# Carrying the tail's pair pipeline across steps with a third buffer set, sharing a PSUM bank with the histogram, and reordering the layer-norm prologue

A Trainium2 kernel in raw Bass, reviewed for correctness before it was run.

## The reference

~~~python
import numpy as np
import jax
import jax.numpy as jnp
def _softmax(x, axis=-1):
    return jax.nn.softmax(x, axis=axis)
def _gelu(x):
    return jax.nn.gelu(x, approximate=True)
def _silu(x):
    return jax.nn.silu(x)
def _sigmoid(x):
    return jax.nn.sigmoid(x)
def _layernorm(x, axis=-1, eps=1e-05):
    m = jnp.mean(x, axis=axis, keepdims=True)
    v = jnp.var(x, axis=axis, keepdims=True)
    return (x - m) / jnp.sqrt(v + eps)
def _scatter_add(tgt, idx, src, axis=0):
    return tgt.at[idx].add(src)
def _segment_sum(src, seg, n):
    return jax.ops.segment_sum(src, seg, n)
kernel_name = 'mk_gnn_preln_d1_gnn_r16_14283c'
def setup_inputs(seed: int=0):
    np.random.seed(seed)
    _w = jnp.asarray
    def _rec_inputs():
        import jax
        import jax.numpy as jnp
        _gk = jax.random.key(seed)
        x = -0.000202 + 1 * jax.random.normal(jax.random.fold_in(_gk, 1), (6250, 128), jnp.float32)
        src = jax.random.randint(jax.random.fold_in(_gk, 2), (200000,), 0, 6250, jnp.int32)
        dst = jnp.minimum((6250 * jax.random.uniform(jax.random.fold_in(_gk, 3), (200000,)) ** 2.0).astype(jnp.int32), 99999)
        _o = jnp.argsort(dst, stable=True)
        src = src[_o]
        dst = dst[_o]
        return (x, src, dst)
    x, src, dst = _rec_inputs()
    def _L0_gnn_setup():
        import jax, jax.numpy as jnp
        import numpy as np
        N = 3125
        E = 50000
        DIN = 128
        H = 256
        DOUT = 128
        NEG_SLOPE = 0.01
        def _lin(key, din, dout):
            return jax.random.normal(key, (din, dout), jnp.float32) * (1.0 / np.sqrt(din))
        def _sage_conv(x, src, dst, Wl, bl, Wr):
            agg = jax.ops.segment_max(x[src], dst, num_segments=x.shape[0])
            agg = jnp.where(jnp.isfinite(agg), agg, 0.0)
            return agg @ Wl + bl + x @ Wr
        key = jax.random.key(seed)
        ks = jax.random.split(key, 10)
        return {'x': jax.random.normal(ks[0], (N, DIN), jnp.float32), 'edge_index': jax.random.randint(ks[1], (2, E), 0, N, dtype=jnp.int64), 'Wl1': _lin(ks[2], DIN, H), 'bl1': jnp.zeros((H,), jnp.float32), 'Wr1': _lin(ks[3], DIN, H), 'Wl2': _lin(ks[4], H, H), 'bl2': jnp.zeros((H,), jnp.float32), 'Wr2': _lin(ks[5], H, H), 'Wl3': _lin(ks[6], H, DOUT), 'bl3': jnp.zeros((DOUT,), jnp.float32), 'Wr3': _lin(ks[7], H, DOUT)}
    _L0_gnn_all = _L0_gnn_setup()
    _L0_gnn_in = {k: v for k, v in _L0_gnn_all.items() if k in ('Wl1', 'bl1', 'Wr1', 'Wl2', 'bl2', 'Wr2', 'Wl3', 'bl3', 'Wr3')}
    del _L0_gnn_all
    return {'x': x, 'src': src, 'dst': dst, 'L0_gnn_Wl1': _L0_gnn_in['Wl1'], 'L0_gnn_bl1': _L0_gnn_in['bl1'], 'L0_gnn_Wr1': _L0_gnn_in['Wr1'], 'L0_gnn_Wl2': _L0_gnn_in['Wl2'], 'L0_gnn_bl2': _L0_gnn_in['bl2'], 'L0_gnn_Wr2': _L0_gnn_in['Wr2'], 'L0_gnn_Wl3': _L0_gnn_in['Wl3'], 'L0_gnn_bl3': _L0_gnn_in['bl3'], 'L0_gnn_Wr3': _L0_gnn_in['Wr3']}
def reference(x, src, dst, L0_gnn_Wl1, L0_gnn_bl1, L0_gnn_Wr1, L0_gnn_Wl2, L0_gnn_bl2, L0_gnn_Wr2, L0_gnn_Wl3, L0_gnn_bl3, L0_gnn_Wr3):
    import jax
    import jax.numpy as jnp
    def _L0_gnn_ref(x, edge_index, Wl1, bl1, Wr1, Wl2, bl2, Wr2, Wl3, bl3, Wr3):
        import jax, jax.numpy as jnp
        import numpy as np
        N = 3125
        E = 50000
        DIN = 128
        H = 256
        DOUT = 128
        NEG_SLOPE = 0.01
        def _lin(key, din, dout):
            return jax.random.normal(key, (din, dout), jnp.float32) * (1.0 / np.sqrt(din))
        def _sage_conv(x, src, dst, Wl, bl, Wr):
            agg = jax.ops.segment_max(x[src], dst, num_segments=x.shape[0])
            agg = jnp.where(jnp.isfinite(agg), agg, 0.0)
            return agg @ Wl + bl + x @ Wr
        src, dst = (edge_index[0], edge_index[1])
        h = jax.nn.leaky_relu(_sage_conv(x, src, dst, Wl1, bl1, Wr1), NEG_SLOPE)
        h = jax.nn.leaky_relu(_sage_conv(h, src, dst, Wl2, bl2, Wr2), NEG_SLOPE)
        h = jax.nn.leaky_relu(_sage_conv(h, src, dst, Wl3, bl3, Wr3), NEG_SLOPE)
        return h
    edge_index = jnp.stack([src, dst])
    h = jnp.maximum(_layernorm(x, axis=-1), 0.0)
    x = x + _L0_gnn_ref(h, edge_index, L0_gnn_Wl1, L0_gnn_bl1, L0_gnn_Wr1, L0_gnn_Wl2, L0_gnn_bl2, L0_gnn_Wr2, L0_gnn_Wl3, L0_gnn_bl3, L0_gnn_Wr3)
    return x
_drawn_inputs = setup_inputs
def setup_inputs(seed=0):
    import zlib
    import numpy as np
    out = dict(_drawn_inputs(seed))
    spreads = {'L0_gnn_bl1': (0.0, 0.27), 'L0_gnn_bl2': (0.0, 0.1), 'L0_gnn_bl3': (0.0, 0.285)}
    factors = {}
    for name, (base, spread) in spreads.items():
        noise = np.random.default_rng([zlib.crc32(name.encode()), seed]).standard_normal(out[name].shape)
        drawn = base * np.exp(spread * noise) if base else spread * noise
        out[name] = jnp.asarray(drawn.astype(out[name].dtype))
    for name, factor in factors.items():
        out[name] = (out[name] * factor).astype(out[name].dtype)
    return out
~~~

## The kernel before

This version passed the check below.

Parts that the change does not touch are left out, as marked.

~~~python
from contextlib import ExitStack
import concourse.bass as bass
from concourse import mybir
ALU = mybir.AluOpType
ACT = mybir.ActivationFunctionType
AXIS = mybir.AxisListType
F32 = mybir.dt.float32
BF16 = mybir.dt.bfloat16
I32 = mybir.dt.int32
U32 = mybir.dt.uint32
P = 128
LANE_BITS = 7
BLOCKS = 9
BLOCK_COLS = 6
RING_COLS = BLOCKS * BLOCK_COLS
TAIL_TILES = 10
TAIL_PAIRS = TAIL_TILES // 2
SHARES = (0, 4, TAIL_TILES)
BUFFERS = (0, 1, 0, 1, 0)
ACT_TILES = 8
DMA = 16
LOWEST = -3.4028234663852886e38
TOP_EXPONENT = 0x7F000000
SLOPE = 0.01
EPS = 1e-5
NO_NODE = 1 << 20
def gnn_program(nc, x, src, dst, weights, out):
    NODES, F_IN = x.shape
    COLS = src.shape[1]
    TILES = NODES // P
    STEPS = COLS // RING_COLS
    TAIL_STEPS = TILES // TAIL_TILES
    PAIRS = TILES // 2
    assert COLS % RING_COLS == 0 and TILES % TAIL_TILES == 0
    assert PAIRS <= STEPS
    shapes = [wl.shape for wl, _, _ in weights]
    F_MAX = max(max(s) for s in shapes)
    KC_MAX = F_MAX // P
    LOG_ROWS = P * COLS + 1
    SCANS_STEP = RING_COLS + 1
    SCANS = STEPS * SCANS_STEP
    STAGED = STEPS * BLOCKS + BLOCKS
    tables = [nc.dram_tensor(f"features_{l}", (NODES, s[0]), F32).ap() for l, s in enumerate(shapes)]
    widths = sorted({s[0] for s in shapes})
    logs = {w: nc.dram_tensor(f"running_max_log_{w}", (LOG_ROWS, w), F32).ap() for w in widths}
    with ExitStack() as ctx:
        def sb(name, shape, dt=F32):
            return ctx.enter_context(nc.sbuf_tensor(name, shape, dt))
        def ps(name, shape, dt=F32):
            return ctx.enter_context(nc.psum_tensor(name, shape, dt))
        def sem(name):
            return ctx.enter_context(nc.semaphore(name))
# ... lines 53 to 56 left out
        HOT = P + TILES
        HOT_WORDS = RING_COLS * HOT // 2
# ... lines 59 to 81 left out
        ones = sb("ones", [P, P])
        prev_last = sb("prev_last", [P, 1], I32)
        cols = sb("cols", [P, 8])
        patch_row = sb("patch_row", [P, 1], I32)
        diag = sb("diag", [P, 2, P])
        join_row = sb("join_row", [P, 2, P])
        stats = sb("stats", [P, TAIL_TILES, 6])
        mean_var = sb("mean_var", [P, TILES, 2])
        std = sb("std", [P, TILES])
        rstd = sb("rstd", [P, TILES])
        shift = sb("shift", [P, TILES])
        eps = sb("eps", [P, 1])
        unsorted = sb("unsorted", [P, 1], I32)
        count = sb("count", [P, TILES])
        total = sb("total", [P, TILES])
        zeros = sb("zeros", [P, 2 * F_MAX])
        empty_row = sb("empty_row", [1, F_MAX])
        no_hot = sb("no_hot", [P, HOT], BF16)
        upto = sb("upto", [P, TILES])
        ends = sb("ends", [P, TILES])
        zero_tiles = sb("zero_tiles", [P, TILES])
        h_in = [sb(f"h_in{b}", [P, F_MAX]) for b in range(2)]
        h_turned = [sb(f"h_turned{b}", [P, KC_MAX, P]) for b in range(2)]
        agg = [sb(f"agg{b}", [P, 2 * F_MAX]) for b in range(2)]
        finite = [sb(f"finite{b}", [P, 2 * F_MAX], I32) for b in range(2)]
        z_sum = [sb(f"z_sum{b}", [P, 2 * F_MAX]) for b in range(2)]
        h_out = [sb(f"h_out{k}", [P, 2 * F_MAX]) for k in range(TAIL_PAIRS)]
        carry = sb("carry", [P, F_MAX])
        carry_scan = sb("carry_scan", [P, KC_MAX, P])
        incoming = sb("incoming", [P, KC_MAX, P])
        patch = sb("patch", [P, F_MAX])
        hist_ps = ps("hist_ps", [P, 512])
        turn_ps = [ps(f"turn_ps{b}", [P, 512]) for b in range(2)]
        mm_ps = [ps(f"mm_ps{b}", [P, 512]) for b in range(2)]
        carry_ps = ps("carry_ps", [P, 512])
        back_ps = ps("back_ps", [P, 512])
        x_loaded = [sem(f"x_loaded{s}") for s in range(TAIL_STEPS)]
        edges_loaded, weights_loaded = sem("edges_loaded"), sem("weights_loaded")
        iota_done, const_done, prep_done = sem("iota_done"), sem("const_done"), sem("prep_done")
        stats_done, var_done, std_done, norm_ready = (
            sem("stats_done"), sem("var_done"), sem("std_done"), sem("norm_ready"))
        h0_scaled, h0_rest_done = sem("h0_scaled"), sem("h0_rest_done")
        h0_done, h0_stored, empty_stored = sem("h0_done"), sem("h0_stored"), sem("empty_stored")
        join_diag, join_spread = sem("join_diag"), sem("join_spread")
        index_staged, gathers_open = sem("index_staged"), sem("gathers_open")
        landed = [sem(f"landed{b}") for b in range(BLOCKS)]
        scan_done = sem("scan_done")
        logged = [sem(f"logged{b}") for b in range(BLOCKS)]
        hot_ready, hot_used = sem("hot_ready"), [sem(f"hot_used{b}") for b in range(BLOCKS)]
        count_ready, count_spread, ends_step = sem("count_ready"), sem("count_spread"), sem("ends_step")
        in_loaded = [sem(f"in_loaded{b}") for b in range(2)]
        in_turned, in_copied, own_mm, own_done = (
# ... lines 134 to 137 left out
        end_staged = sem("end_staged")
        end_landed = [sem(f"end_landed{k}") for k in range(TAIL_TILES)]
        agg_turned, mask_done, guard_open, agg_done = (
            sem("agg_turned"), sem("mask_done"), sem("guard_open"), sem("agg_done"))
# ... lines 142 to 146 left out
        BINS = NODES + 1
        SLOTS = BINS + P
        next_row = nc.dram_tensor("sort_next_row", (SLOTS, 1), F32).ap()
        sorted_src = nc.dram_tensor("sorted_src", (P * COLS, 1), I32).ap()
        sorted_dst = nc.dram_tensor("sorted_dst", (P * COLS, 1), I32).ap()
# ... lines 152 to 165 left out
        LAYERS = len(shapes)
        CONSTS = 15
        PREP = 14
        ENDS = 7
        N_WEIGHTS = 3 * LAYERS * DMA
        PER_OUT = TAIL_STEPS * DMA
        def log_block(l, step, b):
            w = shapes[l][0]
            body = logs[w][0:P * COLS, :].rearrange("(p c) f -> p (c f)", p=P)
            return body[:, bass.ds((step * BLOCKS + b) * (BLOCK_COLS * w), BLOCK_COLS * w)]
        block = ctx.enter_context(nc.Block())
        @block.gpsimd
        def _(pool):
            pool.iota(lane_i[:, :], [[1, P]], base=0, channel_multiplier=0).then_inc(iota_done, 1)
            pool.iota(part_i[:, 0:1], [[0, 1]], base=0, channel_multiplier=1).then_inc(iota_done, 1)
            pool.iota(part_i[:, 1:2], [[0, 1]], base=0, channel_multiplier=COLS).then_inc(iota_done, 1)
            def sort_group(g, place):
                n = g + COLS if place else g
                pool.wait_ge(sort_free, n + 1)
# ... lines 185 to 202 left out
                if place:
                    for what, to in ((s_int[:, 1:2], sorted_src), (s_int[:, 0:1], sorted_dst)):
                        pool.indirect_dma_start(to, bass.IndirectOffsetOnAxis(
                            ap=s_int[:, 4:5].bitcast(U32), axis=0), what, None).then_inc(sort_put, DMA)
                pool.wait_ge(sort_put, g * (3 * DMA) + DMA * (COLS + 3) if place else g * DMA + DMA)
                pool.sem_inc(sort_open, 1)
            pool.wait_ge(unsorted_known, 1)
# ... lines 210 to 230 left out
            for l, (w, _n) in enumerate(shapes):
                if l == 0:
                    pool.wait_ge(h0_stored, DMA * TAIL_STEPS)
                else:
                    for b in range(TAIL_PAIRS):
                        pool.wait_ge(h_stored[b], PER_OUT * l)
                def gather(i, first):
                    for b in range(BLOCKS):
                        pool.wait_ge(index_staged, i * BLOCKS + (STAGED * l + b + 1))
# ... lines 240 to 267 left out
                with pool.Fori(0, TAIL_STEPS) as i:
                    for k in range(TAIL_TILES):
                        h = int(k >= SHARES[1])
                        if k in SHARES:
                            pool.wait_ge(end_staged, i * 2 + (2 * (TAIL_STEPS + 1) * l + h + 1))
                            pool.sem_inc(gathers_open, 1)
                        pool.indirect_dma_start(
                            ring[:, k * w:(k + 1) * w], None, logs[w],
                            bass.IndirectOffsetOnAxis(
                                ap=end_stage[h][:, k - SHARES[h]:k - SHARES[h] + 1].bitcast(U32), axis=0),
                        ).then_inc(end_landed[k], DMA)
        @block.vector
        def _(dve):
            dve.memset(ones[:, :], 1.0).then_inc(const_done, 1)
            dve.memset(eps[:, :], EPS).then_inc(const_done, 1)
            dve.memset(zero_tiles[:, :], 0.0).then_inc(const_done, 1)
            dve.memset(src_t[:, COLS:COLS + RING_COLS], 0).then_inc(const_done, 1)
            dve.memset(end_row[:, TILES:TILES + TAIL_TILES], 0).then_inc(const_done, 1)
            dve.memset(incoming[:, :, :], LOWEST).then_inc(const_done, 1)
            dve.memset(carry[:, :], 0.0).then_inc(scan_done, 1)
            dve.memset(empty_row[:, :], LOWEST).then_inc(const_done, 1)
            dve.memset(no_hot[:, :], 0.0).then_inc(const_done, 1)
            dve.memset(zeros[:, :], 0.0).then_inc(const_done, 1)
            dve.memset(prev_last[0:1, :], -1).then_inc(const_done, 1)
            dve.wait_ge(iota_done, 3)
            dve.tensor_copy(lane[:, :], lane_i[:, :]).then_inc(const_done, 1)
            dve.tensor_copy(lane_bf[:, :], lane_i[:, :]).then_inc(const_done, 1)
            dve.tensor_copy(part[:, :], part_i[:, :]).then_inc(const_done, 1)
            dve.wait_ge(const_done, 13)
            dve.tensor_scalar(ident[:, :], lane[:, :], part[:, 0:1], None, ALU.is_equal).then_inc(const_done, 1)
            dve.tensor_scalar(upper[:, :], lane[:, :], part[:, 0:1], None, ALU.is_ge).then_inc(const_done, 1)
            def statistics(s):
                dve.wait_ge(x_loaded[s], DMA)
                if s:
                    dve.wait_ge(var_done, TAIL_TILES * s)
                for k in range(TAIL_TILES):
                    dve.bn_stats(stats[:, k, :], x_all[:, s * TAIL_TILES + k, :]).then_inc(stats_done, 1)
                dve.wait_ge(stats_done, TAIL_TILES * (s + 1))
                for k in range(TAIL_TILES):
                    dve.bn_aggr(mean_var[:, s * TAIL_TILES + k, :], stats[:, k, :]).then_inc(var_done, 1)
            def normalise(s):
                t = slice(s * TAIL_TILES, (s + 1) * TAIL_TILES)
                dve.wait_ge(std_done, s + 1)
                dve.reciprocal(rstd[:, t], std[:, t]).then_inc(norm_ready, 1)
                dve.wait_ge(norm_ready, 2 * s + 1)
                dve.scalar_tensor_tensor(out=shift[:, t], in0=mean_var[:, t, 0], scalar=-1.0,
                                         in1=rstd[:, t], op0=ALU.mult, op1=ALU.mult).then_inc(norm_ready, 1)
                own_share = slice(s * TAIL_TILES + ACT_TILES, (s + 1) * TAIL_TILES)
                dve.wait_ge(norm_ready, 2 * s + 2)
                for k in range(own_share.start, own_share.stop):
                    dve.tensor_scalar(h0_all[:, k, :], x_all[:, k, :], rstd[:, k:k + 1], shift[:, k:k + 1],
                                      ALU.mult, ALU.add).then_inc(h0_scaled, 1)
                dve.wait_ge(h0_scaled, (TAIL_TILES - ACT_TILES) * (s + 1))
                dve.tensor_scalar(h0_all[:, own_share, :], h0_all[:, own_share, :], 0.0, None,
                                  ALU.max).then_inc(h0_rest_done, 1)
            for s in range(TAIL_STEPS):
                statistics(s)
                if s:
                    normalise(s - 1)
            normalise(TAIL_STEPS - 1)
            dve.wait_ge(edges_loaded, 3 * DMA)
            dve.tensor_tensor(restart[:, 1:COLS], dst_t[:, 1:COLS], dst_t[:, 0:COLS - 1],
                              ALU.is_lt).then_inc(order_checked, 1)
            dve.tensor_tensor(restart[:, 0:1], dst_t[:, 0:1], prev_last[:, :], ALU.is_lt).then_inc(order_checked, 1)
            dve.wait_ge(order_checked, 2)
            dve.tensor_reduce(cols[:, 5:6], restart[:, :], AXIS.X, ALU.add).then_inc(order_checked, 1)
            def sort_group(g, place):
                n = g + COLS if place else g
                done = 5
                dve.wait_ge(sort_loaded, n * (3 * DMA) + 3 * DMA)
                dve.tensor_scalar(s_key_row, s_dst_row, float(NODES), None, ALU.min).then_inc(sort_v, 1)
                dve.tensor_scalar(s_f[:, 0:1], s_int[:, 0:1], float(NODES), None, ALU.min).then_inc(sort_v, 1)
                dve.wait_ge(sort_v, n * done + 2)
                dve.tensor_copy(s_int[:, 2:3], s_f[:, 0:1]).then_inc(sort_keyed, 1)
                dve.tensor_scalar(s_equal, s_key_row, s_f[:, 0:1], None, ALU.is_equal).then_inc(sort_v, 1)
                dve.wait_ge(sort_v, n * done + 3)
                dve.scalar_tensor_tensor(out=s_prior, in0=lane[:, :], scalar=part[:, 0:1], in1=s_equal,
                                         op0=ALU.is_lt, op1=ALU.mult).then_inc(sort_v, 1)
                dve.tensor_reduce(s_f[:, 3:4], s_equal, AXIS.X, ALU.add).then_inc(sort_v, 1)
                dve.wait_ge(sort_v, n * done + 5)
                dve.tensor_reduce(s_f[:, 2:3], s_prior, AXIS.X, ALU.add).then_inc(sort_w, 1)
                dve.wait_ge(sort_w, n * 4 + 1)
# ... lines 350 to 361 left out
                dve.tensor_tensor(s_int[:, 3:4], s_f[:, 7:8], s_f[:, 6:7], ALU.add).then_inc(sort_placed, 1)
                dve.wait_ge(sort_put, g * (3 * DMA) + DMA * (COLS + 3) if place else g * DMA + DMA)
                dve.sem_inc(sort_free, 1)
            dve.wait_ge(order_summed, 1)
            dve.tensor_copy(unsorted[:, :], back_ps[:, 0:1]).then_inc(unsorted_known, 1)
            dve.wait_ge(unsorted_known, 1)
            with dve.If(dve.value_load(unsorted[0:1, 0:1], min_val=0, max_val=1 << 24)):
                dve.wait_ge(h0_stored, DMA * TAIL_STEPS)
                dve.memset(bin_counts, 0.0).then_inc(sort_bins, 1)
                dve.wait_ge(sort_done, DMA)
# ... lines 372 to 382 left out
                dve.wait_ge(sort_done, 6 * DMA)
            def stage_first_step():
                for b in range(BLOCKS):
                    dve.tensor_copy(index_stage[:, b, :], src_t[:, b * BLOCK_COLS:(b + 1) * BLOCK_COLS]
# ... lines 387 to 390 left out
            dve.wait_ge(prep_done, 1)
            dve.tensor_copy(dst_lane[:, :], restart[:, :].bitcast(I32)).then_inc(prep_done, 1)
            dve.wait_ge(prep_done, 2)
            dve.tensor_scalar(restart[:, :].bitcast(I32), dst_t[:, :], LANE_BITS, None,
                              ALU.arith_shift_right).then_inc(prep_done, 1)
            dve.wait_ge(prep_done, 3)
            dve.tensor_copy(dst_tile[:, :], restart[:, :].bitcast(I32)).then_inc(prep_done, 1)
            dve.tensor_copy(cols[:, 0:1], dst_t[:, 0:1]).then_inc(prep_done, 1)
            dve.wait_ge(prep_done, 5)
# ... lines 400 to 418 left out
            for l, (w, n) in enumerate(shapes):
                kc = w // P
                dve.wait_ge(const_done, CONSTS)
                if l:
                    dve.wait_ge(index_staged, STAGED * l)
                if l:
                    stage_first_step()
                with dve.Fori(0, STEPS) as i:
                    for b in range(BLOCKS):
# ... lines 428 to 435 left out
                        for u in range(BLOCK_COLS):
# ... lines 437 to 440 left out
                            dve.scalar_tensor_tensor(
                                out=here, in0=before, scalar=restart[:, bass.ds(i * RING_COLS + c, 1)],
                                in1=here, op0=ALU.add, op1=ALU.max).then_inc(scan_done, 1)
                            if l == 0:
                                dve.tensor_scalar(hot[:, c, 0:P], lane_bf[:, :],
# ... lines 446 to 453 left out
                if l == 0:
                    dve.wait_ge(count_ready, 1)
                    dve.tensor_copy(count[:, :], hist_ps[:, 0:TILES]).then_inc(ends_step, 1)
                    dve.wait_ge(count_spread, 1)
                    dve.tensor_copy(total[:, :], hist_ps[:, TILES:2 * TILES]).then_inc(ends_step, 1)
                    dve.wait_ge(ends_step, 2)
                    dve.tensor_tensor_scan(upto[:, :], total[:, :], zero_tiles[:, :], 0.0,
                                           ALU.add, ALU.add).then_inc(ends_step, 1)
                    dve.wait_ge(ends_step, 3)
                    dve.tensor_tensor(total[:, :], upto[:, :], total[:, :], ALU.subtract).then_inc(ends_step, 1)
                    dve.wait_ge(ends_step, 4)
                    dve.scalar_tensor_tensor(out=ends[:, :], in0=hist_ps[:, 0:TILES],
                                             scalar=-float(1 + P * COLS), in1=total[:, :],
                                             op0=ALU.add, op1=ALU.add).then_inc(ends_step, 1)
                    dve.wait_ge(ends_step, 5)
                    dve.scalar_tensor_tensor(out=upto[:, :], in0=count[:, :], scalar=0.0,
                                             in1=ends[:, :], op0=ALU.is_gt, op1=ALU.mult).then_inc(ends_step, 1)
                    dve.wait_ge(ends_step, 6)
                    dve.tensor_scalar(end_row[:, 0:TILES], upto[:, :], float(P * COLS), None,
                                      ALU.add).then_inc(ends_step, 1)
                dve.wait_ge(carry_turned, l + 1)
                dve.wait_ge(join_diag, 3)
                for c in range(kc):
                    dve.tensor_tensor_scan(carry_scan[:, c, :], join_row[:, 1, :],
                                           carry_ps[:, c * P:(c + 1) * P], 0.0,
                                           ALU.add, ALU.max).then_inc(join_step, 1)
                for c in range(kc):
                    before = sum(s[0] for s in shapes[:l]) // P
                    dve.wait_ge(join_step, before + c + 1)
                    dve.tensor_tensor(incoming[:, c, 1:P], carry_scan[:, c, 0:P - 1],
                                      join_row[:, 0, 1:P], ALU.add).then_inc(incoming_ready, 1)
                dve.wait_ge(incoming_turned, l + 1)
                dve.wait_ge(patch_landed, DMA * (l + 1))
                dve.tensor_tensor(patch[:, 0:w], patch[:, 0:w], back_ps[:, 0:w], ALU.max).then_inc(patched, 1)
                def stage_ends(h, tile):
                    at = tile + SHARES[h]
                    size = SHARES[h + 1] - SHARES[h]
                    dve.tensor_copy(end_stage[h][:, :], end_row[:, bass.ds(at, size)]).then_inc(end_staged, 1)
                def mask(i, q):
                    dve.wait_ge(agg_turned, i * TAIL_PAIRS + (PAIRS * l + q + 1))
                    dve.tensor_scalar(finite[BUFFERS[q]][:, 0:2 * w], turn_ps[BUFFERS[q]][:, 0:2 * w].bitcast(I32),
                                      TOP_EXPONENT, TOP_EXPONENT, ALU.bitwise_and, ALU.bitwise_xor
                                      ).then_inc(mask_done, 1)
                def guard(i, q):
                    b = BUFFERS[q]
                    dve.wait_ge(mask_done, i * TAIL_PAIRS + (PAIRS * l + q + 1))
                    dve.wait_ge(agg_zeroed, i * TAIL_PAIRS + (PAIRS * l + max(q, 1) + 1))
                    dve.sem_inc(guard_open, 1)
                    dve.copy_predicated(agg[b][:, 0:2 * w], finite[b][:, 0:2 * w], turn_ps[b][:, 0:2 * w]
                                        ).then_inc(agg_done, 1)
                def add_own(i, q):
                    dve.wait_ge(z_ready, i * TAIL_PAIRS + (PAIRS * l + q + 1))
                    dve.tensor_tensor(z_sum[BUFFERS[q]][:, 0:2 * n], mm_ps[BUFFERS[q]][:, 0:2 * n],
                                      own[:, bass.ds(i * (TAIL_TILES * n) + q * (2 * n), 2 * n)],
                                      ALU.add).then_inc(sum_done, 1)
                def finish(i, q, first):
                    if not first:
                        dve.wait_ge(h_stored[q], i * DMA + PER_OUT * l)
                    dve.wait_ge(sum_done, i * TAIL_PAIRS + (PAIRS * l + q + 1))
                    made = dve.scalar_tensor_tensor(out=h_out[q][:, 0:2 * n], in0=z_sum[BUFFERS[q]][:, 0:2 * n],
                                                    scalar=SLOPE, in1=z_sum[BUFFERS[q]][:, 0:2 * n],
                                                    op0=ALU.mult, op1=ALU.max)
                    if l < LAYERS - 1:
                        made.then_inc(h_done, 1)
                    else:
                        made.then_inc(act_done, 1)
                        dve.wait_ge(act_done, i * TAIL_PAIRS + (q + 1))
                        dve.tensor_tensor(h_out[q][:, 0:2 * n], h_out[q][:, 0:2 * n],
                                          own[:, bass.ds(i * (TAIL_TILES * n) + (TILES * n + q * 2 * n), 2 * n)],
                                          ALU.add).then_inc(h_done, 1)
                dve.wait_ge(ends_step, ENDS)
                if l:
                    dve.wait_ge(end_staged, 2 * (TAIL_STEPS + 1) * l)
                stage_ends(0, 0)
                stage_ends(1, 0)
                dve.wait_ge(own_done, TILES * (l + 1))
                if l == LAYERS - 1:
                    dve.wait_ge(residual_loaded, DMA)
                def tail(i, first):
                    for q in range(TAIL_PAIRS):
                        mask(i, q)
                        if 2 * q + 2 in SHARES:
                            dve.wait_ge(ends_step, ENDS)
                            stage_ends(SHARES.index(2 * q + 2) - 1, i * TAIL_TILES + TAIL_TILES)
                        if q:
                            add_own(i, q - 1)
                        guard(i, q)
                        if q:
                            finish(i, q - 1, first)
                    add_own(i, TAIL_PAIRS - 1)
                    finish(i, TAIL_PAIRS - 1, first)
                if l == 0:
                    tail(0, True)
                with dve.Fori(1 if l == 0 else 0, TAIL_STEPS) as i:
                    tail(i, False)
        @block.tensor
        def _(pe):
            for b in range(BLOCKS):
                pe.sem_inc(hot_used[b], 1)
            pe.wait_ge(order_checked, 3)
            pe.matmul(back_ps[:, 0:1], ones[:, :], cols[:, 5:6], start=True, stop=True).then_inc(order_summed, 1)
            pe.wait_ge(join_diag, 2)
            for f in range(2):
                mm = pe.matmul(carry_ps[:, f * P:(f + 1) * P], ones[:, :], diag[:, f, :],
                               start=True, stop=True)
            mm.then_inc(join_spread, 1)
            pe.wait_ge(weights_loaded, N_WEIGHTS)
            for l, (w, n) in enumerate(shapes):
                kc = w // P
                def own_pair(j):
                    for p in range(2):
                        pe.wait_ge(in_loaded[p], j * DMA + DMA * (PAIRS * l + 1))
                        for c in range(kc):
                            turn = pe.transpose(turn_ps[p][:, c * P:(c + 1) * P],
                                                h_in[p][:, c * P:(c + 1) * P], ident[:, :])
                        turn.then_inc(in_turned, 1)
                        pe.wait_ge(in_copied, j * 2 + (TILES * l + p + 1))
                        for c in range(kc):
                            pe.matmul(mm_ps[p][:, 0:n], h_turned[p][:, c, :], wr_sb[l][:, c, :],
                                      start=(c == 0), stop=False)
                        pe.matmul(mm_ps[p][:, 0:n], ones[0:1, :], b_sb[l][:, :],
                                  start=False, stop=True).then_inc(own_mm, 1)
                def histogram(i):
                    for b in range(BLOCKS):
                        pe.wait_ge(hot_ready, i * (2 * RING_COLS) + 2 * (b + 1) * BLOCK_COLS)
# ... lines 579 to 583 left out
                if l == 0:
                    pe.wait_ge(const_done, CONSTS)
                    pe.matmul(hist_ps[:, 0:TILES], no_hot[:, 0:P], no_hot[:, P:HOT],
                              start=True, stop=False, skip_group_check=True)
                    with pe.Fori(0, PAIRS) as i:
                        histogram(i)
                        own_pair(i)
                    if STEPS > PAIRS:
                        with pe.Fori(PAIRS, STEPS) as i:
                            histogram(i)
                    pe.matmul(hist_ps[:, 0:TILES], no_hot[:, 0:P], no_hot[:, P:HOT],
                              start=False, stop=True, skip_group_check=True).then_inc(count_ready, 1)
                    pe.wait_ge(ends_step, 1)
                    pe.matmul(hist_ps[:, 0:TILES], upper[:, :], count[:, :], start=True, stop=True)
                    pe.matmul(hist_ps[:, TILES:2 * TILES], ones[:, :], count[:, :],
                              start=True, stop=True).then_inc(count_spread, 1)
                else:
                    with pe.Fori(0, PAIRS) as i:
                        own_pair(i)
                pe.wait_ge(scan_done, SCANS * (l + 1) + 1)
                for c in range(kc):
                    turn = pe.transpose(carry_ps[:, c * P:(c + 1) * P], carry[:, c * P:(c + 1) * P],
                                        ident[:, :])
                turn.then_inc(carry_turned, 1)
                pe.wait_ge(incoming_ready, sum(s[0] for s in shapes[:l + 1]) // P)
                for c in range(kc):
                    turn = pe.transpose(back_ps[:, c * P:(c + 1) * P], incoming[:, c, :], ident[:, :])
                turn.then_inc(incoming_turned, 1)
                def turn_pair(i, q):
                    for t in range(2):
                        k = 2 * q + t
                        pe.wait_ge(end_landed[k], i * DMA + DMA * (TAIL_STEPS * l + 1))
                        for c in range(kc):
                            turn = pe.transpose(turn_ps[BUFFERS[q]][:, t * w + c * P:t * w + (c + 1) * P],
                                                ring[:, k * w + c * P:k * w + (c + 1) * P], ident[:, :])
                    turn.then_inc(agg_turned, 1)
                def project_pair(i, q):
                    b = BUFFERS[q]
                    pe.wait_ge(agg_done, i * TAIL_PAIRS + (PAIRS * l + q + 1))
                    for t in range(2):
                        for c in range(kc):
                            mm = pe.matmul(mm_ps[b][:, t * n:(t + 1) * n],
                                           agg[b][:, t * w + c * P:t * w + (c + 1) * P],
                                           wl_sb[l][:, c, :], start=(c == 0), stop=(c == kc - 1))
                    mm.then_inc(z_ready, 1)
                pe.wait_ge(own_done, TILES * (l + 1))
                with pe.Fori(0, TAIL_STEPS) as i:
                    for q in range(TAIL_PAIRS):
                        turn_pair(i, q)
                        if q:
                            project_pair(i, q - 1)
                    project_pair(i, TAIL_PAIRS - 1)
        @block.scalar
        def _(act):
            act.wait_ge(const_done, CONSTS)
            for s in range(TAIL_STEPS):
                t = slice(s * TAIL_TILES, (s + 1) * TAIL_TILES)
                act.wait_ge(var_done, TAIL_TILES * (s + 1))
                nc.scalar.activation(std[:, t], mean_var[:, t, 1], ACT.Sqrt, bias=eps[:, 0:1]).then_inc(std_done, 1)
                act.wait_ge(norm_ready, 2 * (s + 1))
                for k in range(s * TAIL_TILES, s * TAIL_TILES + ACT_TILES):
                    nc.scalar.activation(h0_all[:, k, :], x_all[:, k, :], ACT.Relu, bias=shift[:, k:k + 1],
                                         scale=rstd[:, k:k + 1]).then_inc(h0_done, 1)
            for b in range(2):
                nc.scalar.activation(agg[b][:, :], zeros[:, :], ACT.Copy).then_inc(agg_zeroed, 1)
            for l, (w, n) in enumerate(shapes):
                if l == 0:
                    act.wait_ge(h0_stored, DMA * TAIL_STEPS)
                else:
                    for b in range(TAIL_PAIRS):
                        act.wait_ge(h_stored[b], PER_OUT * l)
                if l == LAYERS - 1:
                    act.dma_start(own[:, TILES * n:TILES * (n + F_IN)].rearrange("p (t f) -> p t f", f=F_IN),
                                  x.rearrange("(t p) f -> p t f", p=P)).then_inc(residual_loaded, DMA)
                def load(tile, p):
                    act.dma_start(h_in[p][:, 0:w], tables[l][bass.ds(tile * P, P), :]).then_inc(in_loaded[p], DMA)
                def copy_pair(j, more):
                    for p in range(2):
                        act.wait_ge(in_turned, j * 2 + (TILES * l + p + 1))
                        nc.scalar.activation(h_turned[p][:, :, :].rearrange("p c m -> p (c m)")[:, 0:w],
                                             turn_ps[p][:, 0:w], ACT.Copy).then_inc(in_copied, 1)
                        if more:
                            load(j * 2 + (p + 2), p)
                        act.wait_ge(own_mm, j * 2 + (TILES * l + p + 1))
                        act.wait_ge(weights_loaded, N_WEIGHTS)
                        nc.scalar.activation(own[:, bass.ds(j * (2 * n) + p * n, n)], mm_ps[p][:, 0:n],
                                             ACT.Copy).then_inc(own_done, 1)
                load(0, 0)
# ... lines 672 to 675 left out
                with act.Fori(0, TAIL_STEPS) as i:
                    for q in range(TAIL_PAIRS):
                        act.wait_ge(z_ready, i * TAIL_PAIRS + (PAIRS * l + q + 1))
                        nc.scalar.activation(agg[BUFFERS[q]][:, :], zeros[:, :], ACT.Copy).then_inc(agg_zeroed, 1)
        @block.sync
        def _(sp):
            x_rows = x.rearrange("(t p) f -> p t f", p=P)
            h0_rows = tables[0].rearrange("(t p) f -> p t f", p=P)
# ... lines 684 to 691 left out
            for l, (wl, bl, wr) in enumerate(weights):
                sp.dma_start(wr_sb[l][:, :, :], wr.rearrange("(c p) n -> p c n", p=P)).then_inc(weights_loaded, DMA)
                sp.dma_start(wl_sb[l][:, :, :], wl.rearrange("(c p) n -> p c n", p=P)).then_inc(weights_loaded, DMA)
                sp.dma_start(b_sb[l][:, :], bl.rearrange("(a n) -> a n", a=1)).then_inc(weights_loaded, DMA)
            sp.wait_ge(const_done, CONSTS)
            for w in widths:
                sp.dma_start(logs[w][P * COLS:LOG_ROWS, :], empty_row[:, 0:w]).then_inc(empty_stored, DMA)
            for s in range(TAIL_STEPS):
                t = slice(s * TAIL_TILES, (s + 1) * TAIL_TILES)
                sp.wait_ge(h0_done, ACT_TILES * (s + 1))
                sp.wait_ge(h0_rest_done, s + 1)
                sp.dma_start(h0_rows[:, t, :], h0_all[:, t, :]).then_inc(h0_stored, DMA)
            for l, (w, n) in enumerate(shapes):
# ... lines 705 to 710 left out
                with sp.Fori(0, TAIL_STEPS) as i:
                    for q in range(TAIL_PAIRS):
                        sp.wait_ge(h_done, i * TAIL_PAIRS + (PAIRS * l + q + 1))
                        rows = made[bass.ds(i * (TAIL_TILES * P) + q * (2 * P), 2 * P), :]
                        sp.dma_start(rows.rearrange("(t p) f -> p t f", p=P),
# ... lines 716 to 719 left out
def kernel(**inputs):
# ... lines 721 to 728 left out
    cols = -(-edges // (P * RING_COLS)) * RING_COLS
    def filled(a, size, fill):
        whole = np.full(size, fill, a.dtype)
        whole[:a.shape[0]] = a
# ... lines 733 to 744 left out
    given = {
        name: nc.dram_tensor(name, a.shape, mybir.dt.from_np(a.dtype), kind="ExternalInput").ap()
        for name, a in arrays.items()
    }
    out = nc.dram_tensor("out", (rows, arrays["L0_gnn_Wl3"].shape[1]), F32, kind="ExternalOutput").ap()
# ... lines 750 to 754 left out
~~~

## The change

The tail of each layer used to drain at every step, because the last pair of a step and the first pair of the next shared a buffer. A third set of `turn_ps`, `mm_ps`, `agg`, `finite` and `z_sum` now lets PE and DVE start the next step's first pair before the current step finishes, and the histogram gives up its own PSUM bank to pay for it. In the prologue, ScalarE computes each standard deviation one step ahead, one more tile per step moves to DVE, and the sortedness test runs before the last normalisation.

~~~diff
--- before.py
+++ after.py
@@ -15,10 +15,12 @@
 RING_COLS = BLOCKS * BLOCK_COLS
 TAIL_TILES = 10
 TAIL_PAIRS = TAIL_TILES // 2
 SHARES = (0, 4, TAIL_TILES)
-BUFFERS = (0, 1, 0, 1, 0)
-ACT_TILES = 8
+BUFFERS = (0, 1, 0, 1, 2)
+REUSE = tuple(next(d for d in range(1, TAIL_PAIRS + 1) if BUFFERS[q - d] == BUFFERS[q])
+              for q in range(TAIL_PAIRS))
+ACT_TILES = 7
 DMA = 16
 LOWEST = -3.4028234663852886e38
 TOP_EXPONENT = 0x7F000000
 SLOPE = 0.01
@@ -101,19 +103,19 @@
         ends = sb("ends", [P, TILES])
         zero_tiles = sb("zero_tiles", [P, TILES])
         h_in = [sb(f"h_in{b}", [P, F_MAX]) for b in range(2)]
         h_turned = [sb(f"h_turned{b}", [P, KC_MAX, P]) for b in range(2)]
-        agg = [sb(f"agg{b}", [P, 2 * F_MAX]) for b in range(2)]
-        finite = [sb(f"finite{b}", [P, 2 * F_MAX], I32) for b in range(2)]
-        z_sum = [sb(f"z_sum{b}", [P, 2 * F_MAX]) for b in range(2)]
+        agg = [sb(f"agg{b}", [P, 2 * F_MAX]) for b in range(3)]
+        finite = [sb(f"finite{b}", [P, 2 * F_MAX], I32) for b in range(3)]
+        z_sum = [sb(f"z_sum{b}", [P, 2 * F_MAX]) for b in range(3)]
         h_out = [sb(f"h_out{k}", [P, 2 * F_MAX]) for k in range(TAIL_PAIRS)]
         carry = sb("carry", [P, F_MAX])
         carry_scan = sb("carry_scan", [P, KC_MAX, P])
         incoming = sb("incoming", [P, KC_MAX, P])
         patch = sb("patch", [P, F_MAX])
-        hist_ps = ps("hist_ps", [P, 512])
-        turn_ps = [ps(f"turn_ps{b}", [P, 512]) for b in range(2)]
-        mm_ps = [ps(f"mm_ps{b}", [P, 512]) for b in range(2)]
+        turn_ps = [ps(f"turn_ps{b}", [P, 512]) for b in range(3)]
+        mm_ps = [ps(f"mm_ps{b}", [P, 512]) for b in range(3)]
+        hist_ps = mm_ps[2]
         carry_ps = ps("carry_ps", [P, 512])
         back_ps = ps("back_ps", [P, 512])
         x_loaded = [sem(f"x_loaded{s}") for s in range(TAIL_STEPS)]
         edges_loaded, weights_loaded = sem("edges_loaded"), sem("weights_loaded")
@@ -323,15 +325,15 @@
             for s in range(TAIL_STEPS):
                 statistics(s)
                 if s:
                     normalise(s - 1)
-            normalise(TAIL_STEPS - 1)
             dve.wait_ge(edges_loaded, 3 * DMA)
             dve.tensor_tensor(restart[:, 1:COLS], dst_t[:, 1:COLS], dst_t[:, 0:COLS - 1],
                               ALU.is_lt).then_inc(order_checked, 1)
             dve.tensor_tensor(restart[:, 0:1], dst_t[:, 0:1], prev_last[:, :], ALU.is_lt).then_inc(order_checked, 1)
             dve.wait_ge(order_checked, 2)
             dve.tensor_reduce(cols[:, 5:6], restart[:, :], AXIS.X, ALU.add).then_inc(order_checked, 1)
+            normalise(TAIL_STEPS - 1)
             def sort_group(g, place):
                 n = g + COLS if place else g
                 done = 5
                 dve.wait_ge(sort_loaded, n * (3 * DMA) + 3 * DMA)
@@ -489,16 +491,17 @@
                     at = tile + SHARES[h]
                     size = SHARES[h + 1] - SHARES[h]
                     dve.tensor_copy(end_stage[h][:, :], end_row[:, bass.ds(at, size)]).then_inc(end_staged, 1)
                 def mask(i, q):
+                    b = BUFFERS[q % TAIL_PAIRS]
                     dve.wait_ge(agg_turned, i * TAIL_PAIRS + (PAIRS * l + q + 1))
-                    dve.tensor_scalar(finite[BUFFERS[q]][:, 0:2 * w], turn_ps[BUFFERS[q]][:, 0:2 * w].bitcast(I32),
+                    dve.tensor_scalar(finite[b][:, 0:2 * w], turn_ps[b][:, 0:2 * w].bitcast(I32),
                                       TOP_EXPONENT, TOP_EXPONENT, ALU.bitwise_and, ALU.bitwise_xor
                                       ).then_inc(mask_done, 1)
                 def guard(i, q):
-                    b = BUFFERS[q]
+                    b = BUFFERS[q % TAIL_PAIRS]
                     dve.wait_ge(mask_done, i * TAIL_PAIRS + (PAIRS * l + q + 1))
-                    dve.wait_ge(agg_zeroed, i * TAIL_PAIRS + (PAIRS * l + max(q, 1) + 1))
+                    dve.wait_ge(agg_zeroed, i * TAIL_PAIRS + (PAIRS * l + q + 4 - REUSE[q % TAIL_PAIRS]))
                     dve.sem_inc(guard_open, 1)
                     dve.copy_predicated(agg[b][:, 0:2 * w], finite[b][:, 0:2 * w], turn_ps[b][:, 0:2 * w]
                                         ).then_inc(agg_done, 1)
                 def add_own(i, q):
@@ -528,25 +531,26 @@
                 stage_ends(1, 0)
                 dve.wait_ge(own_done, TILES * (l + 1))
                 if l == LAYERS - 1:
                     dve.wait_ge(residual_loaded, DMA)
-                def tail(i, first):
-                    for q in range(TAIL_PAIRS):
+                def tail(i, first, last):
+                    for q in range(1, TAIL_PAIRS + 1 - last):
                         mask(i, q)
                         if 2 * q + 2 in SHARES:
-                            dve.wait_ge(ends_step, ENDS)
                             stage_ends(SHARES.index(2 * q + 2) - 1, i * TAIL_TILES + TAIL_TILES)
-                        if q:
-                            add_own(i, q - 1)
                         guard(i, q)
-                        if q:
-                            finish(i, q - 1, first)
-                    add_own(i, TAIL_PAIRS - 1)
-                    finish(i, TAIL_PAIRS - 1, first)
+                        add_own(i, q - 1)
+                        finish(i, q - 1, first)
+                    if last:
+                        add_own(i, TAIL_PAIRS - 1)
+                        finish(i, TAIL_PAIRS - 1, first)
+                mask(0, 0)
+                guard(0, 0)
                 if l == 0:
-                    tail(0, True)
-                with dve.Fori(1 if l == 0 else 0, TAIL_STEPS) as i:
-                    tail(i, False)
+                    tail(0, True, False)
+                with dve.Fori(1 if l == 0 else 0, TAIL_STEPS - 1) as i:
+                    tail(i, False, False)
+                tail(TAIL_STEPS - 1, False, True)
         @block.tensor
         def _(pe):
             for b in range(BLOCKS):
                 pe.sem_inc(hot_used[b], 1)
@@ -609,13 +613,14 @@
                 for c in range(kc):
                     turn = pe.transpose(back_ps[:, c * P:(c + 1) * P], incoming[:, c, :], ident[:, :])
                 turn.then_inc(incoming_turned, 1)
                 def turn_pair(i, q):
+                    b = BUFFERS[q % TAIL_PAIRS]
                     for t in range(2):
-                        k = 2 * q + t
-                        pe.wait_ge(end_landed[k], i * DMA + DMA * (TAIL_STEPS * l + 1))
+                        k = (2 * q + t) % TAIL_TILES
+                        pe.wait_ge(end_landed[k], i * DMA + DMA * (TAIL_STEPS * l + q // TAIL_PAIRS + 1))
                         for c in range(kc):
-                            turn = pe.transpose(turn_ps[BUFFERS[q]][:, t * w + c * P:t * w + (c + 1) * P],
+                            turn = pe.transpose(turn_ps[b][:, t * w + c * P:t * w + (c + 1) * P],
                                                 ring[:, k * w + c * P:k * w + (c + 1) * P], ident[:, :])
                     turn.then_inc(agg_turned, 1)
                 def project_pair(i, q):
                     b = BUFFERS[q]
@@ -625,27 +630,35 @@
                             mm = pe.matmul(mm_ps[b][:, t * n:(t + 1) * n],
                                            agg[b][:, t * w + c * P:t * w + (c + 1) * P],
                                            wl_sb[l][:, c, :], start=(c == 0), stop=(c == kc - 1))
                     mm.then_inc(z_ready, 1)
+                def tail(i, last):
+                    for q in range(1, TAIL_PAIRS + 1 - last):
+                        turn_pair(i, q)
+                        project_pair(i, q - 1)
+                    if last:
+                        project_pair(i, TAIL_PAIRS - 1)
                 pe.wait_ge(own_done, TILES * (l + 1))
-                with pe.Fori(0, TAIL_STEPS) as i:
-                    for q in range(TAIL_PAIRS):
-                        turn_pair(i, q)
-                        if q:
-                            project_pair(i, q - 1)
-                    project_pair(i, TAIL_PAIRS - 1)
+                turn_pair(0, 0)
+                with pe.Fori(0, TAIL_STEPS - 1) as i:
+                    tail(i, False)
+                tail(TAIL_STEPS - 1, True)
         @block.scalar
         def _(act):
-            act.wait_ge(const_done, CONSTS)
-            for s in range(TAIL_STEPS):
+            def deviation(s):
                 t = slice(s * TAIL_TILES, (s + 1) * TAIL_TILES)
                 act.wait_ge(var_done, TAIL_TILES * (s + 1))
                 nc.scalar.activation(std[:, t], mean_var[:, t, 1], ACT.Sqrt, bias=eps[:, 0:1]).then_inc(std_done, 1)
+            act.wait_ge(const_done, CONSTS)
+            deviation(0)
+            for s in range(TAIL_STEPS):
+                if s < TAIL_STEPS - 1:
+                    deviation(s + 1)
                 act.wait_ge(norm_ready, 2 * (s + 1))
                 for k in range(s * TAIL_TILES, s * TAIL_TILES + ACT_TILES):
                     nc.scalar.activation(h0_all[:, k, :], x_all[:, k, :], ACT.Relu, bias=shift[:, k:k + 1],
                                          scale=rstd[:, k:k + 1]).then_inc(h0_done, 1)
-            for b in range(2):
+            for b in range(3):
                 nc.scalar.activation(agg[b][:, :], zeros[:, :], ACT.Copy).then_inc(agg_zeroed, 1)
             for l, (w, n) in enumerate(shapes):
                 if l == 0:
                     act.wait_ge(h0_stored, DMA * TAIL_STEPS)
~~~

## The check

The check is the build for the chip, then a run in the instruction-level simulator with its race detector on. The run must end, and the outputs must be finite and agree with the reference within bounds. The ways it can end:

A. it passes
B. a data race: two accesses to the same memory (SBUF, PSUM or DRAM) that nothing orders, a PSUM bank conflict among them
C. a semaphore race: a wait that different increments can meet, or an increment or clear that is not ordered with a wait and can change what the wait sees
D. deadlock or hang: instructions wait on each other for ever, whether the build finds the cycle, the simulator stops, or the run times out
E. NaN or inf turns up in an output or on the way
F. wrong values: finite, but they differ from the reference by more than the check allows
G. a read of memory that was never written or still holds another tile's data, or an access out of bounds
H. the build refuses the kernel: no space, an operand or instruction that the hardware rules do not allow, or a check of the builder such as low-precision accumulation
I. the chip stops the program with an error

## The review, before the run

The sizes are NODES = 6400, TILES = 50, TAIL_STEPS = 5, PAIRS = 25 and STEPS = 29. Number the pairs g = 25l + 5i + q. `BUFFERS = (0, 1, 0, 1, 2)` gives `REUSE = (3, 3, 2, 2, 5)`, so no buffer returns sooner than two pairs later.

**Counts per layer.**
- PE turns 1 + 4·5 + 4 = 25 pairs and projects 4·5 + 4 + 1 = 25.
- DVE masks and guards 1 + 20 + 4 = 25. For l = 0 the 20 are the peeled `tail(0, True, False)` plus three trips.
- `q = 5` gives `agg_turned` ≥ 5(i+1) + 25l + 1, the next step's pair 0.
- In `turn_pair`, `q // TAIL_PAIRS` adds one landing and `k` wraps to 0 and 1.
- `stage_ends` still runs at q = 1 and q = 4, so `end_staged` rises by 12 = 2·(TAIL_STEPS+1).

**`agg`.** ScalarE zeroes three buffers at the start, then one after each pair, so the count is 3 + g + 1 after pair g. The guard of g needs the zeroing of g − REUSE, a count of g + 4 − REUSE, which is the code's value. First uses need 1, 2, 4, 5 and 3. At a layer's start the value is 25l + 1, which covers pair 25l − 3, the last user of buffer 0.

**`turn_ps`.** PE reaches `turn_pair(g)` after `project_pair(g-2)`, which waited `agg_done` of g − 2. Both DVE reads of that bank are then over, which suffices for REUSE ≥ 2.

**`mm_ps`.** This deserves the least trust, because `guard(q)` now precedes `add_own(q-1)`. `project_pair(g)` waits `agg_done` of g. On DVE that guard follows `finish` of g − 2, which waited `sum_done` for `add_own` of g − 2. The margin is exactly two and REUSE never falls below it.

**`finite`, `z_sum`.** `mask(g)` follows `add_own(g-2)`, whose `z_ready` wait came after that pair's `agg_done`. `z_sum` is written and read on DVE only, with `sum_done` between write and read.

**`hist_ps = mm_ps[2]`.** The open histogram group shares the loop with `own_pair`, which touches only `mm_ps[0]` and `mm_ps[1]`. A start flag clears only its own bank, so the counts survive. DVE's last read of the histogram increments `ends_step` to 5. DVE waits for ENDS = 7 before any guard, and PE's first projection into that bank waits `agg_done` of pair 4. Later layers have no histogram.

**Gathers.** `end_stage[0]` is rewritten after `mask(i, 1)` waited for the turn of tiles 0–3, so those gathers have landed and PE has read their ring columns. Share 1 follows `mask(i, 4)` likewise. The dropped inner `ends_step` wait repeats one made earlier on DVE in each layer.

**Deadlock.** `turn_pair(i, 5)` needs tiles 0 and 1 of the next step, staged at q = 1. `guard(g)` needs at most `z_ready` of g − 2, which PE produces before `turn_pair(g)`. No cycle appears.

**Layer boundary.** `h_in` loads wait for every `h_stored`. The tail still waits `own_done` before `turn_pair(0, 0)`.

**Prologue.** `deviation(s+1)` needs only `statistics(s+1)`, which DVE runs before `normalise(s)`, so the engines do not cross. The h0 waits use `ACT_TILES`, and DVE's share counts 3(s+1). The edge test writes `restart` and `cols`; ScalarE's last ReLUs could already overlap it before this change.

**Space.** PSUM holds 3 + 3 + 1 + 1 = 8 one-bank tensors, the full eight in the Trainium skill's "PSUM — Partial Sum Buffer", provided the omitted lines allocate none. SBUF grows by 6 KiB per partition. If `hot` and the x and h0 tiles are views of `ring` or `own`, as the sizes suggest, the total is roughly 195 KiB or less, below the 208 KiB of "SBUF — State Buffer". Those declarations are not shown, so this is the main residual risk.

**Numerics.** The arithmetic is unchanged. Tile 7 of each step moves from a fused ReLU to multiply-add then max.

Chances: A 89%, B 3%, C 1%, D 2%, E 0.5%, F 1%, G 0.5%, H 2.5%, I 0.5%.

Forecast: A.

## The result

The version passed the check.

## Which parts matter

Each of these was run through the same check:

- the change without its part at lines 498 to 548 (from `b = BUFFERS[q]`) of the kernel before: failed with a data race ("RaceCondition: Single-core race (core 0) / WRITE(agg0) without proper synchronization with prior op WRITE(agg0) which is Activation instruction #194, but this WRITE is only synchronized with Activation instructions through #193. / Prior Instruction I-5298 : ACT Activation wait:S[z_ready]>=R[Activation_tmp_5295] out=[dt.float32@agg0_set:[[512, 128], [1, 512]]] in=[dt.float32@zeros_set:[[512, 128], [1, 512]], 0, 1, 0] func=ActivationFunctionType.Copy  update:S[agg_zeroed]++1")
- the change without its part at lines 643 to 647 (from `act.wait_ge(norm_ready, 2 * (s + 1))`) of the kernel before: failed with a data race ("RaceCondition: Single-core race (core 0) / WRITE(zeros) without proper synchronization with prior op READ(zeros) which is Activation instruction #2, but this WRITE is only synchronized with Activation instructions through #0. / Prior Instruction I-5350 : ACT Activation out=[dt.float32@agg1_set:[[512, 128], [1, 512]]] in=[dt.float32@zeros_set:[[512, 128], [1, 512]], 0, 1, 0] func=ActivationFunctionType.Copy  update:S[agg_zeroed]++1")

## Why

The version passed, so the run found no fault in the counts that it exercised. The two runs with a part left out bear on two of the orderings.

**`agg` zeroing count.** ScalarE now makes three opening zeroings and then one after each projected pair, so `agg_zeroed` stands at g + 4 after the zeroing of pair g = 25l + 5i + q. A guard must wait for the zeroing of the last pair that used its buffer, g − REUSE. That gives `PAIRS * l + q + 4 - REUSE[q % TAIL_PAIRS]`, or 1, 2, 4, 5, 3 for q = 0 to 4 of the first step, and 6 for `q = 5`.

The first run restored the old guard and the old DVE tail. The old wait, `max(q, 1) + 1`, asks for 3 at q = 2, and the three opening zeroings already supply 3. Pair 2 needs 4, the zeroing of `agg0` after pair 0.

The tool's numbers fit if DMA starts on ScalarE are counted. There are 5 square roots, 35 ReLUs, 3 opening zeroings, 100 activations of `copy_pair` and 50 loads, 193 in all. #193 is then the last `own` copy, which DVE has waited for through `own_done`. #194 is the zeroing after pair 0 of layer 0, which nothing orders with the guard of pair 2. Some of the load lines are left out; 50 follows from the `in_loaded` waits.

The old expression was right for two opening zeroings and the old buffer order. Changing the buffers without the count leaves the wait one short at q = 2 and q = 3.

**Start of ScalarE.** The second run reports a write of `zeros` against an earlier read by Activation instruction #2, whose output is `agg1`. The likely reading is that the left-out part held `act.wait_ge(const_done, CONSTS)`, `deviation(0)`, the new loop head and, at line 647, `range(3)`. Then the `norm_ready` wait and the ReLUs fall into the body of `deviation`, which is never called, and the opening zeroings come first, agg0 as #1 and agg1 as #2, before DVE's `memset` of `zeros`.

In the passing version, `act.wait_ge(const_done, CONSTS)` precedes everything ScalarE does, and the `var_done` waits in `deviation` order the same `memset` again, because DVE waits for its constants before `statistics`. This run takes all those waits away together, so it does not test the `const_done` wait alone, the third opening zeroing alone, or the one-step-ahead deviations.

**`turn_ps` and `mm_ps`.** PE runs `project_pair(g-2)` before `turn_pair(g)`, and that projection waits for `agg_done` of pair g − 2, which follows both DVE reads of its `turn_ps` bank. `project_pair(g)` waits for the guard of g, which on DVE follows `add_own` and `finish` of g − 2. Both arguments need a reuse distance of at least two, and `REUSE = (3, 3, 2, 2, 5)` gives it. A cycle of buffers with distance one would break both (not run).

**Histogram in `mm_ps[2]`.** `own_pair` uses only `mm_ps[0]` and `mm_ps[1]`, so nothing else opens a group in that bank while the histogram accumulates. DVE waits for `ENDS` before its first guard, and PE's first projection into the bank waits for pair 4's guard. An `own_pair` that cycled over three banks would write into the open histogram (not run).

**Gathers across steps.** `q // TAIL_PAIRS` adds one landing for the pair that belongs to the next step, and `k` wraps to tiles 0 and 1. Without that term PE could transpose the previous step's rows (not run).

**Not settled.** The first run removes guard and DVE tail together, so it does not show the new tail alone to be needed. Neither run isolates the shared bank, the moved sortedness test or `ACT_TILES = 7`. The left-out declarations are covered only by the pass itself. The sort code behind `dve.If` should not have run at all, since `setup_inputs` sorts the edges by `dst`, so the pass says little about it beyond the build.

## On a chip

No chip run is shown. The Trainium skill's "PSUM — Partial Sum Buffer" states that two engines on one bank and quadrant at once raise an error and that a wrong accumulation flag gives wrong numbers silently, so the bank shared by `hist_ps` and `mm_ps[2]` rests on chip on the same semaphores and start flags. Whether the longer overlap saves time is not shown either.

## The review in hindsight

The forecast was right. What decided it was counting the reuse of each buffer as a distance in pairs and testing the waits on the buffers of the tail against it. For `agg` the review found "the count is 3 + g + 1 after pair g" and the needed value g + 4 − REUSE, which the code has. The first run with a part left out fails where the old expression falls one short of that value.

There is one small gap. The prologue paragraph argued about `deviation` and `normalise` but did not name `act.wait_ge(const_done, CONSTS)`, which the change moves, nor the order between the `memset` of `zeros` and its ScalarE readers, which that wait gives and the `var_done` waits give again. The second run points at that ordering.

The review gave least trust to `mm_ps`, where its own argument shows a margin of exactly two. No run tests that place alone. The SBUF total of roughly 195 KiB was an estimate over declarations that are not printed; the build settled that the kernel fits.

## What to carry to other kernels

When a ring of buffers grows, recompute every wait that counts refills: the opening refills shift the count, and the reuse distance of each position shifts it again. The first run shows that a wait left in its old form can be one short and already met by the opening refills. When a prologue is rearranged, check that a wait which covers the constants still precedes every reader on that engine, since the second run, with those waits most likely all gone from the start of ScalarE, raced on `zeros`.
